# A change to a kernel

A Trainium2 kernel in raw Bass. Each change is traced through the code before it is run; then its result is given, and at the end why.

## The inputs

From the reference program:

~~~python
kernel_name = 'mk_flamingo_gated_d1_seqx_r4_c9df8a'
~~~

The reference program's inputs, by name, type and shape:

~~~text
x: float32 [16, 128, 1024]
ctx_4096: float32 [16, 128, 1024]
g_xattn: float32 [1]
g_ffn: float32 [1]
L0_xattn_Wq: float32 [1024, 1024]
L0_xattn_bq: float32 [1024]
L0_xattn_Wk: float32 [1024, 1024]
L0_xattn_bk: float32 [1024]
L0_xattn_Wv: float32 [1024, 1024]
L0_xattn_bv: float32 [1024]
L0_xattn_interference: float32 [16, 4, 4]
L0_xattn_amp: float32 [1]
L0_xattn_Wo: float32 [1024, 1024]
L0_xattn_bo: float32 [1024]
L0_ffn_W_org: float32 [1024, 1024]
L0_ffn_lora_down: float32 [8, 1024, 64]
L0_ffn_lora_up: float32 [8, 64, 1024]
L0_ffn_lora_keys: float32 [8, 128]
L0_ffn_Wq: float32 [128, 1024]
~~~

## The kernel

This version passes the check below. Parts that the changes do not touch are left out, as marked.

~~~python
from contextlib import ExitStack
import concourse.bass as bass
from concourse import mybir
F32 = mybir.dt.float32
F32R = mybir.dt.float32r
ALU = mybir.AluOpType
ACT = mybir.ActivationFunctionType
AX = mybir.AxisListType
P = 128
EPS = 1e-5
class Job:
    def __init__(self, pe, dve, act=None, reads=0, pe_wait=None, act_wait=None, dve_wait=None,
                 act_pre=None, dve_pre=None):
        self.pe, self.dve, self.act, self.reads = pe, dve, act, reads
        self.pe_wait, self.act_wait, self.dve_wait = pe_wait, act_wait, dve_wait
        self.act_pre, self.dve_pre = act_pre, dve_pre
class Line:
    def __init__(self, banks, filled, scaled, emptied):
        self.banks, self.jobs = banks, []
        self.filled, self.scaled, self.emptied = filled, scaled, emptied
    def add(self, job):
        self.jobs.append(job)
        return len(self.jobs)
    def bank(self, n):
        return self.banks[n % len(self.banks)]
    def wait_filled(self, eng, end):
        eng.wait_ge(self.filled, sum(1 for job in self.jobs[:end] if job.pe))
    def run_tensor(self, pe):
        ring = len(self.banks)
        for n, job in enumerate(self.jobs):
            need = max(n + 1 - ring, job.reads, 0)
            if job.pe:
                if need:
                    pe.wait_ge(self.emptied, need)
                if job.pe_wait:
                    job.pe_wait(pe)
                job.pe(self.bank(n)).then_inc(self.filled, 1)
    def run_scalar(self, act):
        for n, job in enumerate(self.jobs):
# ... lines 40 to 47 left out
    def run_vector(self, dve):
        scaled = 0
        for n, job in enumerate(self.jobs):
            if job.dve_pre:
                job.dve_pre(dve)
            if job.act:
                scaled += 1
                dve.wait_ge(self.scaled, scaled)
            else:
                self.wait_filled(dve, n + 1)
            if job.dve_wait:
                job.dve_wait(dve)
            job.dve(self.bank(n)).then_inc(self.emptied, 1)
def build(nc, x, ctx_cols, g_xattn, g_ffn, wq, wk, wv, biases, interference, amp, wo_rows, bo,
          w_org_rows, down_rows, lora_up, keys_cols, w_key, out):
    NB, S, D = x.shape
    _, NH, NM = interference.shape
    DK = D // (NH * NM)
    HM = NH * NM
    NE, R, _ = lora_up.shape
    NK = w_key.shape[0]
    T = NB * S
    KC = D // P
    GB = 4
    NG = NB // GB
    GT = GB * S
    HALF = 512
    LC = NE * R // P
    STACK = 3 * DK
    KROWS, QROWS = STACK + 2, STACK + 4
    ROWS = 2 * STACK + 2
    OCT = P // DK
    NOCT = HM // OCT
    PAIRS = HM // 2
# ... lines 82 to 84 left out
    k_rows = nc.dram_tensor("k_rows", (NB, NOCT, 2, KROWS, 4 * P), F32, kind="Internal").ap()
    q_rows = nc.dram_tensor("q_rows", (NB, NOCT, 2, QROWS, 4 * P), F32, kind="Internal").ap()
    v_pad = nc.dram_tensor("v_pad", (T, PAIRS * 2 * 32), F32, kind="Internal").ap()
    x_mid = nc.dram_tensor("x_mid", (T, D), F32, kind="Internal").ap()
    top = ExitStack()
    with top:
        def sem(name):
            return top.enter_context(nc.semaphore(name))
        def sb(name, shape, dt=F32, stack=top):
            return stack.enter_context(nc.sbuf_tensor(name, shape, dt))
        def arriving(name, rows, before=0):
            with ExitStack() as overlaid:
                if before:
                    sb(f"{name}_before", [P, before], stack=overlaid)
                tile = sb(name, [P, rows, D], stack=overlaid)
            return [tile[:, j, :] for j in range(rows)]
        banks = [top.enter_context(nc.psum_tensor(f"bank{i}", [P, HALF], F32)) for i in range(8)]
# ... lines 102 to 111 left out
        def split_hi(hi, bank_ap, **kw):
            return nc.scalar.activation(hi, bank_ap, ACT.Copy, **kw)
        def split_lo(lo, bank_ap, hi):
            return nc.vector.tensor_tensor(lo, bank_ap, hi.bitcast(F32), ALU.subtract)
# ... lines 116 to 124 left out
        def half_place(place, i, width):
            part = place[:, i * KC // 2:(i + 1) * KC // 2, :]
            return part.rearrange("p a (b c) -> p (a b) c", c=width)
        tin = arriving("tin", 2)
        with ExitStack() as overlaid:
            h_lo = sb("h_lo", [P, LC, GT], F32R, overlaid)
        first_q = sb("first_q", [ROWS, 2, 4, P], F32R)
        first_k, second_k = (sb(n, [ROWS, 4, P], F32R) for n in ("first_k", "second_k"))
        KQ = 6
        s_kq = [sem(f"s_kq{i}") for i in range(KQ)]
        def load_kq(sp, o, k_tile, q_tile, landed):
            b, c = o // NOCT, o % NOCT
            k_flat = k_rows[b, c].rearrange("a r f -> (a r) f")
            q_flat = q_rows[b, c].rearrange("a r f -> (a r) f")
            sp.dma_start(k_tile[:].rearrange("r p t -> r (p t)").bitcast(F32), k_flat[0:ROWS, :]).then_inc(landed, 16)
            sp.dma_start(q_tile[0:KROWS, 0].rearrange("r p t -> r (p t)").bitcast(F32),
                         q_flat[0:KROWS, :]).then_inc(landed, 16)
            sp.dma_start(q_tile[STACK:ROWS, 1].rearrange("r p t -> r (p t)").bitcast(F32),
                         q_flat[KROWS:2 * KROWS, :]).then_inc(landed, 16)
        proj = ExitStack()
        w0_hi, w0_lo = (sb(n, [P, KC, D], F32R, proj) for n in ("w0_hi", "w0_lo"))
        mix = sb("mix", [P, KC, P], stack=proj)
        bias_mixed = sb("bias_mixed", [P, 2, KC], stack=proj)
        bv_row = sb("bv_row", [P, D], stack=proj)
        bcol = sb("bcol", [P, 3, KC], stack=proj)
        NRAW = 3
        raw = [sb(f"raw{i}", [P, D], F32, proj) for i in range(NRAW)]
# ... lines 152 to 161 left out
            def _(sp):
                with nc.allow_non_contiguous_dma(reason="a few hundred small elements"):
                    sp.dma_start(jrow[:], interference).then_inc(s_in, 16)
                    sp.dma_start(amp_col[:], amp.partition_broadcast(P)).then_inc(s_in, 16)
                    sp.dma_start(raw[0][:], wk[0:P, :]).then_inc(s_raw[0], 16)
                    sp.dma_start(graw[:, 0:1], g_xattn.partition_broadcast(P)).then_inc(s_gate, 16)
                    sp.dma_start(graw[:, 1:2], g_ffn.partition_broadcast(P)).then_inc(s_gate, 16)
                    sp.dma_start(bcol[:], biases).then_inc(s_bias, 16)
                for i in range(2):
                    sp.dma_start(tin[i], ctx_cols[i]).then_inc(s_tin[i], 16)
                for i in range(1, NRAW):
                    sp.dma_start(raw[i][:], wk[i * P:(i + 1) * P, :]).then_inc(s_raw[i], 16)
                sp.wait_ge(s_bias, 16)
            @block.gpsimd
            def _(pool):
                pool.memset(ident[:], 0.0).then_inc(s_id, 1)
                pool.wait_ge(s_id, 1)
                pool.affine_select(out=ident[:], in_=ident[:], compare_op=ALU.not_equal, fill=1.0, base=0,
                                   pattern=[[-1, P]], channel_multiplier=1).then_inc(s_id, 1)
            @block.scalar
            def _(act):
                act.wait_ge(s_gate, 2 * 16)
                act.activation(gates[:], graw[:], ACT.Tanh).then_inc(s_g, 1)
            @block.vector
            def _(dve):
                dve.wait_ge(s_id, 2)
                dve.tensor_reduce(group[:], ident[:].rearrange("p (g f) -> p g f", f=NM), AX.X, ALU.add)
                dve.tensor_reduce(side[:], ident[:].rearrange("p (g h f) -> p h g f", h=2, f=DK), AX.XY, ALU.add)
                dve.tensor_reduce(same[:], ident[:].rearrange("p (g f) -> p f g", f=NM), AX.X, ALU.add)
                dve.wait_ge(s_in, 2 * 16)
                link(dve.tensor_scalar(jrow[:], jrow[:], amp_col[:, 0:1], 0.1, ALU.mult, ALU.mult))
                link(dve.tensor_tensor(jrow[:], jrow[:], same[:].unsqueeze(1).to_broadcast([P, NH, NM]), ALU.add))
                by_head = mix[:].rearrange("r c (a d h x) -> r c h x a d", a=2, d=DK, h=2)
                for c in range(KC):
                    for h2 in range(2):
                        dve.tensor_tensor(
                            by_head[:, c, h2],
                            jrow[:, 2 * c + h2, :].rearrange("r (x a) -> r x a", a=2).unsqueeze(3).to_broadcast([P, 2, 2, DK]),
                            group[:, h2 * DK:(h2 + 1) * DK].unsqueeze(1).unsqueeze(1).to_broadcast([P, 2, 2, DK]), ALU.mult)
# ... lines 201 to 216 left out
            def release(self, slot, end):
                self.last[slot] = end
        def mixed_chunk(line, ring, w, c, w_hi, w_lo, reads=0):
# ... lines 220 to 235 left out
        def split_chunk(line, ring, src, hi, lo, reads=0):
# ... lines 237 to 246 left out
        def transpose_jobs(line, tile, wait, hi, lo, sums=None):
# ... lines 248 to 276 left out
            def vector_stages(self, n, tile, landed):
                def first_half(dve):
                    if n:
                        dve.wait_ge(self.s_done, n)
                    landed(dve)
                    dve.bn_stats(self.stats[:, 0, :], tile[:, 0:HALF])
                def variance(dve):
                    link(dve.bn_stats(self.stats[:, 1, :], tile[:, HALF:D]))
                    link(dve.bn_aggr(self.mv[:], self.stats[:]))
                    dve.tensor_scalar(self.mv[:, 1:2], self.mv[:, 1:2], EPS, None, ALU.add).then_inc(self.s_stat, 1)
                def inverse(dve):
                    dve.wait_ge(self.s_root, n + 1)
                    inverse_root(dve, self.mv[:, 1:2], self.root[:], self.rstd[:], self.tmp[:])
                def normalise(dve):
                    dve.tensor_scalar(tile[:], tile[:], self.mv[:, 0:1], self.rstd[:, 0:1],
                                      ALU.subtract, ALU.mult).then_inc(self.s_done, 1)
                return first_half, variance, inverse, normalise
# ... lines 294 to 298 left out
            def scalar_step(self, n):
                def pre(act):
                    act.wait_ge(self.s_stat, n + 1)
                    act.activation(self.root[:], self.mv[:, 1:2], ACT.Sqrt).then_inc(self.s_root, 1)
                return pre
            def done(self, n):
                return lambda eng: eng.wait_ge(self.s_done, n + 1)
        def run_phase(block, line, plan, stores_end=None):
            @block.sync
            def _(sp):
                for _, step in sorted(plan, key=lambda e: e[0]):
                    step(sp)
                if stores_end:
                    stores_end(sp)
            @block.tensor
            def _(pe):
                line.run_tensor(pe)
            @block.scalar
            def _(act):
                line.run_scalar(act)
            @block.vector
            def _(dve):
                line.run_vector(dve)
        def new_line(tag):
            return Line(banks, sem(f"s_filled_{tag}"), sem(f"s_scaled_{tag}"), sem(f"s_emptied_{tag}"))
        with proj, ExitStack() as st, nc.Block() as block:
            cT_hi, cT_lo, odd_hi, odd_lo = (
                half_place(place, i, P).rearrange("p (i k) c -> p i k c", i=GB)
                for place in (place_a, place_b) for i in range(2))
            wv_hi, wv_lo, wo_hi, wo_lo = place_b, place_c, place_a, place_c
            stage_hi = [sb(f"stage_hi{i}", [P, GT], F32R, st) for i in range(2)]
            stage_lo = [sb(f"stage_lo{i}", [P, GT], F32R, st) for i in range(2)]
            v_out = [sb(f"v_out{i}", [P, PAIRS // 2, 2, 32], F32, st) for i in range(2)]
            spare = v_out[1][:].rearrange("p q a d -> p (q a d)")
            norm = LayerNorm("x", st)
            s_stage = [sem(f"s_stage{i}") for i in range(2)]
# ... lines 335 to 338 left out
            def x_place(g):
                return (cT_hi, cT_lo) if g % 2 == 0 else (odd_hi, odd_lo)
# ... lines 341 to 471 left out
            def wk_chunk(c):
                wk_end[c] = mixed_chunk(line, ring, wk, c, w0_hi, w0_lo)
# ... lines 474 to 510 left out
            def wo_chunk(c, previous):
                split_chunk(line, ring, wo_rows[c * P:(c + 1) * P, :], wo_hi[:, c, :], wo_lo[:, c, :], reads=previous)
            for g in range(NG):
                for c in range(KC):
# ... lines 515 to 522 left out
                    if (g, c) == (NG - 1, 0):
# ... lines 524 to 528 left out
                        def store_rows(sp):
# ... lines 530 to 534 left out
                            for i in range(2):
                                sp.dma_start(q_all[:, (at + 2 * i) * width:(at + 2 * i + 2) * width], zeros).then_inc(s_rows, 16)
                            sp.dma_start(k_all[:, at * width:(at + 2) * width], ones).then_inc(s_rows, 16)
                        plan.append((len(line.jobs) + 0.65, store_rows))
                    if (g, c) == (NG - 1, 1):
                        def zero_first(dve):
                            line.wait_filled(dve, t_end[2 * NB - 1])
                            dve.memset(first_q[:].bitcast(F32), 0.0).then_inc(s_cleared, 1)
                        job.dve_pre = zero_first
                        def load_first_oct(sp):
                            sp.wait_ge(s_cleared, 1)
                            sp.wait_ge(s_rows, 3 * 16)
                            sp.wait_ge(s_stage[0], 96 * (NG * KC // 2 + 1))
                            load_kq(sp, 0, first_k, first_q, s_kq[0])
                        plan.append((len(line.jobs) + 0.7, load_first_oct))
                if g == NG - 2:
                    free_places = len(line.jobs)
            wo_chunk(KC - 1, free_places)
            def stores_end(sp):
                for i in range(2):
                    sp.wait_ge(s_stage[i], 96 * NG * KC)
                    sp.wait_ge(s_vst[i], 16 * NB)
            run_phase(block, line, plan, stores_end)
        wo_hi, wo_lo = place_a, place_c
        dn_hi, dn_lo = (half_place(place_b, i, NE * R) for i in range(2))
        v_place = [sb(f"v_place{i}", [P, 2 * D]) for i in range(2)]
        with ExitStack() as overlaid:
            dn_raw = [sb(f"dn_raw{i}", [P, NE * R], F32, overlaid) for i in range(2)]
            bo_row = sb("bo_row", [P, D], F32, overlaid)
        h_tiles = arriving("h_hi_first", 2)
        h_hi = sb("h_hi", [P, LC, GT], F32R)
        yin, raw_d = ([v_place[i][:, j * D:(j + 1) * D] for j in range(2)] for i in range(2))
        first_y = yin + h_tiles
        s_raw_d = [sem(f"s_raw_d{i}") for i in range(2)]
        with ExitStack() as st, nc.Block() as block:
            q_in = [first_q] + [sb(f"q_in{i}", [ROWS, 2, 4, P], F32R, st) for i in range(1, KQ)]
            k_in = [first_k, second_k] + [sb(f"k_in{i}", [ROWS, 4, P], F32R, st) for i in range(2, KQ)]
            v_in = [v[:].rearrange("p (q a d) -> p q a d", a=2, d=32) for v in v_place]
            NPT = 5
            probT = [sb(f"probT{i}", [P, 2, 2, 2, P], F32, st) for i in range(NPT)]
            NS = 3
# ... lines 576 to 582 left out
            oT_lo = [sb(f"oT_lo{i}", [P, 4, P], F32R, st) for i in range(2)]
            xb = [sb(f"xb{i}", [P, D], F32, st) for i in range(2)]
            gated = sb("gated", [P, HALF], F32, st)
            one_bank, two_bank, v_bank, o_bank = (banks[2 * i:2 * i + 2] for i in range(4))
            norm = LayerNorm("c", st)
            s_first = [sem(f"s_first{i}") for i in range(GB)]
            s_neg = [sem(f"s_neg{i}") for i in range(KQ)]
# ... lines 590 to 596 left out
                sem(n) for n in ("s_one", "s_part", "s_fold", "s_max", "s_nhi", "s_nlo", "s_two", "s_exp", "s_pv", "s_s0",
                                 "s_sum", "s_o0", "s_o", "s_turn", "s_rec", "s_inv", "s_n", "s_ohi", "s_olo", "s_proj",
                                 "s_y", "s_x2", "s_bo", "s_bog", "s_xbo", "s_dhi", "s_dlo"))
            OCTS, HALVES = NB * NOCT, 2 * NB
            LAG = 3
            FIRST_V, O_LAG = 4 + LAG, 9
            SLOTS = FIRST_V + 4 * (HALVES - 1) + O_LAG + 8
            def half_at(s, lag):
                h, rest = divmod(s - FIRST_V - lag, 4)
                return h if rest == 0 and 0 <= h < HALVES else None
            def proj_at(s):
                h, j = divmod(s - FIRST_V - O_LAG, 4)
                if not 0 <= h < HALVES or j == 3:
                    return []
                return [(h, i // 4, i % 4) for i in ((0, 1, 2, 3, 4, 5, 6, 7)[8 * j // 3:8 * (j + 1) // 3])]
            NORMS = [((2, 0, 1, 3)[j], OCTS + LAG + 1 + 4 * j) for j in range(GB)]
            def dn_at(s):
                h = half_at(s, 2)
                return h // 2 - 1 if h is not None and h % 2 and 0 <= h // 2 - 1 < KC else None
            @block.sync
            def _(sp):
                def load_oct(o):
                    if 0 < o < KQ:
                        sp.wait_ge(s_zero[o % 2], (o + 1) // 2)
                    if o >= KQ:
                        sp.wait_ge(s_two, 2 * (o - KQ) + 2)
                    if o:
                        load_kq(sp, o, k_in[o % KQ], q_in[o % KQ], s_kq[o % KQ])
                def place_max(o):
                    sp.wait_ge(s_nlo, o + 1)
                    sp.dma_start(q_in[o % KQ][STACK:KROWS].rearrange("r a p (b t) -> r (a p b) t", t=32).bitcast(F32),
                                 neg[o % NS][:].bitcast(F32)).then_inc(s_neg[o % KQ], 16)
                def load_dn(n):
                    if n >= 2:
                        sp.wait_ge(s_dlo, n - 1)
                    sp.dma_start(dn_raw[n % 2][:], down_rows[n * P:(n + 1) * P, :]).then_inc(s_dn[n % 2], 16)
                def load_first(i):
                    if i == 0:
                        sp.wait_ge(s_pv, HALVES - 2)
                    if i == 2:
                        sp.wait_ge(s_dlo, KC)
                        for j in range(4):
                            sp.wait_ge(s_x2st[j % 2][j // 2], 2 * 16)
                    sp.dma_start(first_y[i], x_mid[i * P:(i + 1) * P, :]).then_inc(s_first[i], 16)
                for o in range(1, LAG):
                    load_oct(o)
                for s in range(SLOTS):
                    if 1 <= s <= OCTS:
                        place_max(s - 1)
                    if s + LAG < OCTS:
                        load_oct(s + LAG)
                    if s == 0:
                        sp.dma_start(bo_row[:], bo.partition_broadcast(P)).then_inc(s_bo, 16)
                    if s == FIRST_V + 4 * (HALVES - 3) + 1:
                        for i in (2, 0, 1):
                            load_first(i)
                    if s == FIRST_V + 4 * (HALVES - 1) + 9:
                        sp.wait_ge(s_xbo, 2 * NB)
                        load_first(3)
                        sp.wait_ge(s_pv, HALVES)
                        sp.dma_start(raw_d[0][0:NK, 0:NE], keys_cols).then_inc(s_raw_d[0], 16)
                        sp.dma_start(raw_d[1], w_key).then_inc(s_raw_d[1], 16)
                    n = dn_at(s + 6)
                    if n is not None:
                        load_dn(n)
                for i in range(4):
                    sp.wait_ge(s_x2st[i % 2][i // 2], 16 * (NB // 2))
            @block.tensor
            def _(pe):
                def project(h, out, c):
                    b, k, slot = h // 2, 4 * (h % 2) + c, h % 2
                    cols = slice(out * HALF, (out + 1) * HALF)
                    if out == 0 and c == 0:
                        pe.wait_ge(s_olo, h + 1)
                    if c == 0 and h % 2 == 0 and b:
                        pe.wait_ge(s_y, 2 * (b - 1) + out + 1)
                    hi, lo = oT_hi[slot], oT_lo[slot]
                    pe.matmul(o_bank[out][:], hi[:, c, :], wo_hi[:, k, cols], start=(k == 0), stop=False)
                    pe.matmul(o_bank[out][:], hi[:, c, :], wo_lo[:, k, cols], start=False, stop=False)
                    last = pe.matmul(o_bank[out][:], lo[:, c, :], wo_hi[:, k, cols], start=False, stop=(k == KC - 1))
                    if c == 3:
                        last.then_inc(s_proj, 1)
                def fold(o):
                    if o < OCTS:
                        pe.wait_ge(s_part, 2 * o + 2)
                        pe.transpose(one_bank[0][0:32, 0:P], part[o % NS][:].rearrange("k a p b -> k (a p b)"),
                                     ident[:]).then_inc(s_fold, 1)
                for s in range(SLOTS):
                    work = proj_at(s)
                    if s < OCTS:
                        slot = s % KQ
                        pe.wait_ge(s_kq[slot], 48 * (s // KQ + 1))
                        for p in range(4):
                            if s and p == 0:
                                pe.wait_ge(s_max, s)
                            dst = one_bank[p // 2][:].rearrange("k (a p q) -> k a p q", a=2, p=2)[:, :, p % 2, :]
                            last = pe.matmul(dst, k_in[slot][:, p, :], q_in[slot][:, :, p, :], start=True, stop=True,
                                             skip_group_check=True)
                            if p % 2:
                                last.then_inc(s_one, 1)
                    h = half_at(s, 0)
                    if h is not None:
                        b = h // 2
                        pe.wait_ge(s_exp, 8 * h + 8)
                        pe.wait_ge(s_v[b % 2][h % 2], 16 * (b // 2 + 1))
                        if h:
                            pe.wait_ge(s_o, h)
                        for i in range(4):
                            o = 4 * h + i
                            for a in range(2):
                                for p in range(4):
                                    last = pe.matmul(
                                        v_bank[a][32 * p:32 * p + 32, i * P:(i + 1) * P],
                                        v_in[b % 2][:, 4 * (o % NOCT) + p, a, :], probT[o % NPT][:, p // 2, a, p % 2, :],
                                        start=True, stop=True, skip_group_check=True)
                        last.then_inc(s_pv, 1)
                        fold(s)
                    for part_of in work[:(len(work) + 1) // 2]:
                        project(*part_of)
                    o = s - LAG
                    if 0 <= o < OCTS:
                        slot = o % KQ
                        pe.wait_ge(s_neg[slot], 16 * (o // KQ + 1))
                        for p in range(4):
                            if o and p % 2 == 0:
                                pe.wait_ge(s_exp, 2 * o - 1 + p // 2)
                            dst = two_bank[p // 2][:].rearrange("k (a p q) -> k a p q", a=2, p=2)[:, :, p % 2, :]
                            last = pe.matmul(dst, k_in[slot][:, p, :], q_in[slot][:, :, p, :], start=True, stop=True,
                                             skip_group_check=True)
                            if p % 2:
                                last.then_inc(s_two, 1)
                    if h is None:
                        fold(s)
                    for part_of in work[(len(work) + 1) // 2:]:
                        project(*part_of)
            @block.scalar
            def _(act):
                def gate(b, out):
                    act.wait_ge(s_proj, 4 * b + 2 + out + 1)
                    if b or out:
                        act.wait_ge(s_x2, 2 * b + out)
                    act.activation(gated[:], o_bank[out][:], ACT.Copy, scale=gates[:, 0:1]).then_inc(s_y, 1)
# ... lines 739 to 747 left out
                    cols = slice(out * HALF, (out + 1) * HALF)
                    act.wait_ge(s_x2, 2 * b + out + 1)
                    act.dma_start(x_mid[b * P:(b + 1) * P, cols], xb[b % 2][:, cols]).then_inc(s_x2st[b % 2][out], 16)
                for s in range(SLOTS):
                    h = half_at(s, O_LAG + 4)
                    if h is not None and h % 2:
                        gate(h // 2, 1)
# ... lines 755 to 802 left out
                            norm.scalar_step(n)(act)
            @block.vector
            def _(dve):
                for i in range(1, KQ, 2):
                    dve.memset(q_in[i][:].bitcast(F32), 0.0).then_inc(s_zero[1], 1)
                for s in range(SLOTS):
                    if s < OCTS:
                        at = s % NS
                        for i in range(2):
                            dve.wait_ge(s_one, 2 * s + i + 1)
                            dve.tensor_reduce(part[at][:, :, 2 * i:2 * i + 2, :].rearrange("k a p b -> k a (p b)"),
                                              one_bank[i][:].rearrange("k (a b t) -> k a b t", a=2, t=32), AX.X, ALU.max,
                                              negate=True, apply_transpose=True).then_inc(s_part, 1)
                        dve.wait_ge(s_fold, s + 1)
                        if s >= NS:
                            dve.wait_ge(s_nlo, s - NS + 1)
                        dve.tensor_reduce(negmax[at][:], one_bank[0][0:32, 0:P].rearrange("c (i q) -> c q i", i=4), AX.X,
                                          ALU.min).then_inc(s_max, 1)
                    if s == 1:
                        dve.wait_ge(s_bo, 16)
                        dve.tensor_scalar(bo_row[:], bo_row[:], gates[:, 0:1], None, ALU.mult).then_inc(s_bog, 1)
                    h = half_at(s, 4)
                    if h is not None:
                        dve.wait_ge(s_rec, 2 * h + 2)
                        if h:
                            dve.wait_ge(s_n, h)
                        dve.transpose(inv[:], rec[:].unsqueeze(3).to_broadcast([P, HALF // 32, 2, DK])).then_inc(s_inv, 1)
                    h = half_at(s, 1)
                    if h is not None:
                        dve.wait_ge(s_s0, h + 1)
                        dve.scalar_tensor_tensor(out=raw_s[:], in0=v_bank[0][:], scalar=side[:, 1:2], in1=raw_s[:],
                                                 op0=ALU.mult, op1=ALU.add).then_inc(s_sum, 1)
                    h = half_at(s, 2)
                    if h is not None:
                        dve.wait_ge(s_sum, h + 1)
                        dve.transpose(sums_t[:], raw_s[:]).then_inc(s_turn, 1)
                    h = half_at(s, 3)
                    if h is not None:
                        dve.wait_ge(s_turn, h + 1)
                        by_head = sums_t[:].rearrange("p (c a d) -> p c a d", a=2, d=DK)
                        for a in range(2):
                            dve.reciprocal(rec[:, :, a:a + 1], by_head[:, :, 1 - a, 0:1]).then_inc(s_rec, 1)
                        dve.wait_ge(s_o0, h + 1)
                        dve.scalar_tensor_tensor(out=raw_o[:], in0=v_bank[1][:], scalar=side[:, 1:2], in1=raw_o[:],
                                                 op0=ALU.mult, op1=ALU.add).then_inc(s_o, 1)
                    for n, (i, start) in enumerate(NORMS):
                        if start <= s < start + 4:
                            stages = norm.vector_stages(n, first_y[i], lambda dve: dve.wait_ge(s_first[i], 16))
                            stages[s - start](dve)
            @block.gpsimd
            def _(pool):
                for i in range(2, KQ, 2):
                    pool.memset(q_in[i][:].bitcast(F32), 0.0).then_inc(s_zero[0], 1)
                def add_gated(b, out):
                    cols = slice(out * HALF, (out + 1) * HALF)
                    pool.wait_ge(s_y, 2 * b + out + 1)
                    pool.wait_ge(s_xbo, 2 * b + out + 1)
                    pool.tensor_tensor(xb[b % 2][:, cols], xb[b % 2][:, cols], gated[:], ALU.add).then_inc(s_x2, 1)
                def add_bias(b, out):
                    cols = slice(out * HALF, (out + 1) * HALF)
                    if out == 0:
                        pool.wait_ge(s_bog, 1)
                    pool.wait_ge(s_xb[b % 2][out], 16 * (b // 2 + 1))
                    pool.tensor_tensor(xb[b % 2][:, cols], xb[b % 2][:, cols], bo_row[:, cols], ALU.add).then_inc(s_xbo, 1)
                for s in range(SLOTS):
                    if s < OCTS:
                        at = s % NS
                        pool.wait_ge(s_max, s + 1)
                        if s >= NS:
                            pool.wait_ge(s_neg[(s - NS) % KQ], 16 * ((s - NS) // KQ + 1))
                        pool.tensor_copy(neg[at][0:32], negmax[at][:]).then_inc(s_nhi, 1)
                        pool.wait_ge(s_nhi, s + 1)
                        pool.tensor_tensor(neg[at][32:64], negmax[at][:], neg[at][0:32].bitcast(F32),
                                           ALU.subtract).then_inc(s_nlo, 1)
                        pool.wait_ge(s_nlo, s + 1)
                    h = half_at(s, 5)
                    if h is not None:
                        pool.wait_ge(s_inv, h + 1)
                        pool.wait_ge(s_o, h + 1)
                        if h:
                            pool.wait_ge(s_olo, h)
                        pool.tensor_tensor(o_norm[:], raw_o[:], inv[:], ALU.mult).then_inc(s_n, 1)
                    h = half_at(s, 7)
                    if h is not None:
                        pool.wait_ge(s_ohi, h + 1)
                        pool.tensor_tensor(oT_lo[h % 2][:].rearrange("p a b -> p (a b)"), o_norm[:],
                                           oT_hi[h % 2][:].rearrange("p a b -> p (a b)").bitcast(F32),
                                           ALU.subtract).then_inc(s_olo, 1)
                    for out, lag in ((0, O_LAG + 3), (1, O_LAG + 5)):
                        h = half_at(s, lag)
                        if h is not None and h % 2:
                            add_gated(h // 2, out)
                    for out, lag in ((0, 2), (1, 8)):
                        h = half_at(s, lag)
                        if h is not None and h % 2:
                            add_bias(h // 2, out)
                    n = dn_at(s - 1)
                    if n is not None:
                        pool.wait_ge(s_dhi, n + 1)
                        pool.tensor_tensor(dn_lo[:, n, :], dn_raw[n % 2][:], dn_hi[:, n, :].bitcast(F32),
                                           ALU.subtract).then_inc(s_dlo, 1)
        with ExitStack() as st, nc.Block() as block:
# ... lines 905 to 933 left out
            ARRIVAL = [g * GB + i for g in range(NG) for i in ((0, 1, 2, 3) if g % 2 == 0 else (3, 0, 1, 2))]
            OUT_ORDER = [g * GB + i for g in range(NG) for i in ((1, 2, 3, 0) if g % 2 == 0 else (0, 1, 2, 3))]
            def slot_of(b):
                return b % GB + b // GB % 2
# ... lines 938 to 1099 left out
            def stores_end(sp):
                for i in range(2):
                    sp.wait_ge(s_ost[i], 16 * (NB // 2))
            run_phase(block, line, plan, stores_end)
def kernel(**inputs):
# ... lines 1105 to 1108 left out
    def att(name):
        return given["L0_xattn_" + name]
    def ffn(name):
        return given["L0_ffn_" + name]
# ... lines 1113 to 1115 left out
    laid = {
# ... lines 1117 to 1124 left out
        "interference": np.tile(att("interference").transpose(1, 0, 2), (P // parts, 1, 1)),
# ... lines 1126 to 1136 left out
    for name, laid_out in laid.items():
        a = np.ascontiguousarray(laid_out)
        arrays[f"in_{name}"] = a
        args.append(nc.dram_tensor(f"in_{name}", a.shape, mybir.dt.from_np(a.dtype), kind="ExternalInput").ap())
    args.append(nc.dram_tensor("out_x", given["x"].shape, F32, kind="ExternalOutput").ap())
# ... lines 1142 to 1145 left out
~~~

## The check

Each version is built for the chip and then run in the instruction-level simulator with its race detector on. The run must end, and the outputs must be finite and agree with the reference within bounds. A version can fail by a data race, a semaphore race, a deadlock, NaN or inf, wrong values, a read of memory that it has not written, or a refusal by the build. The simulator fills memory that was never written with NaN and refuses most reads of bytes that still belong to an earlier tile.

## Change 1, to the kernel above

~~~diff
--- before.py
+++ after.py
@@ -23,6 +23,8 @@
         return len(self.jobs)
     def bank(self, n):
         return self.banks[n % len(self.banks)]
+    def last_use(self, i):
+        return max(n for n, job in enumerate(self.jobs) if job.pe and n % len(self.banks) == i) + 1
     def wait_filled(self, eng, end):
         eng.wait_ge(self.filled, sum(1 for job in self.jobs[:end] if job.pe))
     def run_tensor(self, pe):
@@ -130,7 +132,15 @@
             h_lo = sb("h_lo", [P, LC, GT], F32R, overlaid)
         first_q = sb("first_q", [ROWS, 2, 4, P], F32R)
         first_k, second_k = (sb(n, [ROWS, 4, P], F32R) for n in ("first_k", "second_k"))
-        KQ = 6
+        with ExitStack() as overlaid:
+            mix = sb("mix", [P, KC, P], stack=overlaid)
+            bv_row = sb("bv_row", [P, D], stack=overlaid)
+            v_out = [sb(f"v_out{i}", [P, PAIRS // 2, 2, 32], F32, overlaid) for i in range(2)]
+        with ExitStack() as overlaid:
+            yin, raw_d = ([sb(f"{n}{i}", [P, D], F32, overlaid)[:] for i in range(2)] for n in ("yin", "raw_d"))
+        early_q = {i: sb(f"early_q{i}", [ROWS, 2, 4, P], F32R) for i in (2, 3, 1)}
+        early_k = {i: sb(f"early_k{i}", [ROWS, 4, P], F32R) for i in (2, 3)}
+        KQ, EARLY = 6, 4
         s_kq = [sem(f"s_kq{i}") for i in range(KQ)]
         def load_kq(sp, o, k_tile, q_tile, landed):
             b, c = o // NOCT, o % NOCT
@@ -143,9 +153,7 @@
                          q_flat[KROWS:2 * KROWS, :]).then_inc(landed, 16)
         proj = ExitStack()
         w0_hi, w0_lo = (sb(n, [P, KC, D], F32R, proj) for n in ("w0_hi", "w0_lo"))
-        mix = sb("mix", [P, KC, P], stack=proj)
         bias_mixed = sb("bias_mixed", [P, 2, KC], stack=proj)
-        bv_row = sb("bv_row", [P, D], stack=proj)
         bcol = sb("bcol", [P, 3, KC], stack=proj)
         NRAW = 3
         raw = [sb(f"raw{i}", [P, D], F32, proj) for i in range(NRAW)]
@@ -321,14 +329,15 @@
                 line.run_vector(dve)
         def new_line(tag):
             return Line(banks, sem(f"s_filled_{tag}"), sem(f"s_scaled_{tag}"), sem(f"s_emptied_{tag}"))
-        with proj, ExitStack() as st, nc.Block() as block:
+        attend = top.enter_context(ExitStack())
+        block = attend.enter_context(nc.Block())
+        with proj, ExitStack() as st:
             cT_hi, cT_lo, odd_hi, odd_lo = (
                 half_place(place, i, P).rearrange("p (i k) c -> p i k c", i=GB)
                 for place in (place_a, place_b) for i in range(2))
             wv_hi, wv_lo, wo_hi, wo_lo = place_b, place_c, place_a, place_c
             stage_hi = [sb(f"stage_hi{i}", [P, GT], F32R, st) for i in range(2)]
             stage_lo = [sb(f"stage_lo{i}", [P, GT], F32R, st) for i in range(2)]
-            v_out = [sb(f"v_out{i}", [P, PAIRS // 2, 2, 32], F32, st) for i in range(2)]
             spare = v_out[1][:].rearrange("p q a d -> p (q a d)")
             norm = LayerNorm("x", st)
             s_stage = [sem(f"s_stage{i}") for i in range(2)]
@@ -539,36 +548,46 @@
                     if (g, c) == (NG - 1, 1):
                         def zero_first(dve):
                             line.wait_filled(dve, t_end[2 * NB - 1])
-                            dve.memset(first_q[:].bitcast(F32), 0.0).then_inc(s_cleared, 1)
+                            for q_tile in (first_q, early_q[2], early_q[3]):
+                                dve.memset(q_tile[:].bitcast(F32), 0.0).then_inc(s_cleared, 1)
                         job.dve_pre = zero_first
-                        def load_first_oct(sp):
-                            sp.wait_ge(s_cleared, 1)
-                            sp.wait_ge(s_rows, 3 * 16)
-                            sp.wait_ge(s_stage[0], 96 * (NG * KC // 2 + 1))
-                            load_kq(sp, 0, first_k, first_q, s_kq[0])
-                        plan.append((len(line.jobs) + 0.7, load_first_oct))
+                    if (g, c) == (NG - 1, 4):
+                        def zero_second(dve):
+                            dve.wait_ge(s_rows, 3 * 16)
+                            dve.memset(early_q[1][:].bitcast(F32), 0.0).then_inc(s_cleared, 1)
+                        job.dve_pre = zero_second
+                    if g == NG - 1 and c >= KC - EARLY:
+                        def load_early(sp, o=c - (KC - EARLY)):
+                            sp.wait_ge(s_cleared, EARLY)
+                            sp.wait_ge(s_stage[o % 2], 96 * ((NG * KC + o) // 2 + 1))
+                            load_kq(sp, o, (first_k, second_k, early_k[2], early_k[3])[o],
+                                    early_q[o] if o else first_q, s_kq[o])
+                        plan.append((len(line.jobs) + 0.7, load_early))
                 if g == NG - 2:
                     free_places = len(line.jobs)
             wo_chunk(KC - 1, free_places)
-            def stores_end(sp):
+            run_phase(block, line, plan)
+            project_line = line
+            def projected(eng):
+                eng.wait_ge(project_line.emptied, len(project_line.jobs))
                 for i in range(2):
-                    sp.wait_ge(s_stage[i], 96 * NG * KC)
-                    sp.wait_ge(s_vst[i], 16 * NB)
-            run_phase(block, line, plan, stores_end)
+                    eng.wait_ge(s_stage[i], 96 * NG * KC)
+                    eng.wait_ge(s_vst[i], 16 * NB)
         wo_hi, wo_lo = place_a, place_c
         dn_hi, dn_lo = (half_place(place_b, i, NE * R) for i in range(2))
-        v_place = [sb(f"v_place{i}", [P, 2 * D]) for i in range(2)]
         with ExitStack() as overlaid:
             dn_raw = [sb(f"dn_raw{i}", [P, NE * R], F32, overlaid) for i in range(2)]
             bo_row = sb("bo_row", [P, D], F32, overlaid)
         h_tiles = arriving("h_hi_first", 2)
         h_hi = sb("h_hi", [P, LC, GT], F32R)
-        yin, raw_d = ([v_place[i][:, j * D:(j + 1) * D] for j in range(2)] for i in range(2))
         first_y = yin + h_tiles
         s_raw_d = [sem(f"s_raw_d{i}") for i in range(2)]
-        with ExitStack() as st, nc.Block() as block:
-            q_in = [first_q] + [sb(f"q_in{i}", [ROWS, 2, 4, P], F32R, st) for i in range(1, KQ)]
-            k_in = [first_k, second_k] + [sb(f"k_in{i}", [ROWS, 4, P], F32R, st) for i in range(2, KQ)]
+        with attend, ExitStack() as st:
+            v_place = [sb(f"v_place{i}", [P, 2 * D], F32, st) for i in range(2)]
+            q_in = [first_q] + [early_q[i] for i in range(1, EARLY)] + [
+                sb(f"q_in{i}", [ROWS, 2, 4, P], F32R, st) for i in range(EARLY, KQ)]
+            k_in = [first_k, second_k] + [early_k[i] for i in range(2, EARLY)] + [
+                sb(f"k_in{i}", [ROWS, 4, P], F32R, st) for i in range(EARLY, KQ)]
             v_in = [v[:].rearrange("p (q a d) -> p q a d", a=2, d=32) for v in v_place]
             NPT = 5
             probT = [sb(f"probT{i}", [P, 2, 2, 2, P], F32, st) for i in range(NPT)]
@@ -583,7 +602,8 @@
             oT_lo = [sb(f"oT_lo{i}", [P, 4, P], F32R, st) for i in range(2)]
             xb = [sb(f"xb{i}", [P, D], F32, st) for i in range(2)]
             gated = sb("gated", [P, HALF], F32, st)
-            one_bank, two_bank, v_bank, o_bank = (banks[2 * i:2 * i + 2] for i in range(4))
+            turn = [(len(project_line.jobs) - 2 + i) % len(banks) for i in range(len(banks))]
+            one_bank, two_bank, v_bank, o_bank = ([banks[i] for i in turn[2 * j:2 * j + 2]] for j in range(4))
             norm = LayerNorm("c", st)
             s_first = [sem(f"s_first{i}") for i in range(GB)]
             s_neg = [sem(f"s_neg{i}") for i in range(KQ)]
@@ -616,12 +636,11 @@
             @block.sync
             def _(sp):
                 def load_oct(o):
-                    if 0 < o < KQ:
-                        sp.wait_ge(s_zero[o % 2], (o + 1) // 2)
-                    if o >= KQ:
+                    if o < KQ:
+                        sp.wait_ge(s_zero[o % 2], 1)
+                    else:
                         sp.wait_ge(s_two, 2 * (o - KQ) + 2)
-                    if o:
-                        load_kq(sp, o, k_in[o % KQ], q_in[o % KQ], s_kq[o % KQ])
+                    load_kq(sp, o, k_in[o % KQ], q_in[o % KQ], s_kq[o % KQ])
                 def place_max(o):
                     sp.wait_ge(s_nlo, o + 1)
                     sp.dma_start(q_in[o % KQ][STACK:KROWS].rearrange("r a p (b t) -> r (a p b) t", t=32).bitcast(F32),
@@ -631,29 +650,28 @@
                         sp.wait_ge(s_dlo, n - 1)
                     sp.dma_start(dn_raw[n % 2][:], down_rows[n * P:(n + 1) * P, :]).then_inc(s_dn[n % 2], 16)
                 def load_first(i):
-                    if i == 0:
-                        sp.wait_ge(s_pv, HALVES - 2)
+                    if i < 2:
+                        sp.wait_ge(s_two, 2 * (OCTS - KQ + i) + 2)
                     if i == 2:
                         sp.wait_ge(s_dlo, KC)
                         for j in range(4):
                             sp.wait_ge(s_x2st[j % 2][j // 2], 2 * 16)
                     sp.dma_start(first_y[i], x_mid[i * P:(i + 1) * P, :]).then_inc(s_first[i], 16)
-                for o in range(1, LAG):
-                    load_oct(o)
+                projected(sp)
                 for s in range(SLOTS):
+                    if EARLY <= s + LAG < OCTS:
+                        load_oct(s + LAG)
                     if 1 <= s <= OCTS:
                         place_max(s - 1)
-                    if s + LAG < OCTS:
-                        load_oct(s + LAG)
                     if s == 0:
                         sp.dma_start(bo_row[:], bo.partition_broadcast(P)).then_inc(s_bo, 16)
-                    if s == FIRST_V + 4 * (HALVES - 3) + 1:
+                    if s == OCTS - KQ + 4 + LAG:
                         for i in (2, 0, 1):
                             load_first(i)
                     if s == FIRST_V + 4 * (HALVES - 1) + 9:
                         sp.wait_ge(s_xbo, 2 * NB)
                         load_first(3)
-                        sp.wait_ge(s_pv, HALVES)
+                        sp.wait_ge(s_two, 2 * OCTS)
                         sp.dma_start(raw_d[0][0:NK, 0:NE], keys_cols).then_inc(s_raw_d[0], 16)
                         sp.dma_start(raw_d[1], w_key).then_inc(s_raw_d[1], 16)
                     n = dn_at(s + 6)
@@ -676,46 +694,30 @@
                     last = pe.matmul(o_bank[out][:], lo[:, c, :], wo_hi[:, k, cols], start=False, stop=(k == KC - 1))
                     if c == 3:
                         last.then_inc(s_proj, 1)
+                def first_pass(o, i):
+                    if o < OCTS:
+                        slot = o % KQ
+                        if i == 1:
+                            pe.wait_ge(s_kq[slot], 48 * (o // KQ + 1))
+                        elif o:
+                            pe.wait_ge(s_max, o)
+                        if o == 0:
+                            pe.wait_ge(project_line.emptied, project_line.last_use(turn[i]))
+                        for p in (2 * i, 2 * i + 1):
+                            dst = one_bank[i][:].rearrange("k (a p q) -> k a p q", a=2, p=2)[:, :, p % 2, :]
+                            last = pe.matmul(dst, k_in[slot][:, p, :], q_in[slot][:, :, p, :], start=True, stop=True,
+                                             skip_group_check=True)
+                        last.then_inc(s_one, 1)
                 def fold(o):
-                    if o < OCTS:
+                    if 0 <= o < OCTS:
                         pe.wait_ge(s_part, 2 * o + 2)
                         pe.transpose(one_bank[0][0:32, 0:P], part[o % NS][:].rearrange("k a p b -> k (a p b)"),
                                      ident[:]).then_inc(s_fold, 1)
-                for s in range(SLOTS):
-                    work = proj_at(s)
-                    if s < OCTS:
-                        slot = s % KQ
-                        pe.wait_ge(s_kq[slot], 48 * (s // KQ + 1))
-                        for p in range(4):
-                            if s and p == 0:
-                                pe.wait_ge(s_max, s)
-                            dst = one_bank[p // 2][:].rearrange("k (a p q) -> k a p q", a=2, p=2)[:, :, p % 2, :]
-                            last = pe.matmul(dst, k_in[slot][:, p, :], q_in[slot][:, :, p, :], start=True, stop=True,
-                                             skip_group_check=True)
-                            if p % 2:
-                                last.then_inc(s_one, 1)
-                    h = half_at(s, 0)
-                    if h is not None:
-                        b = h // 2
-                        pe.wait_ge(s_exp, 8 * h + 8)
-                        pe.wait_ge(s_v[b % 2][h % 2], 16 * (b // 2 + 1))
-                        if h:
-                            pe.wait_ge(s_o, h)
-                        for i in range(4):
-                            o = 4 * h + i
-                            for a in range(2):
-                                for p in range(4):
-                                    last = pe.matmul(
-                                        v_bank[a][32 * p:32 * p + 32, i * P:(i + 1) * P],
-                                        v_in[b % 2][:, 4 * (o % NOCT) + p, a, :], probT[o % NPT][:, p // 2, a, p % 2, :],
-                                        start=True, stop=True, skip_group_check=True)
-                        last.then_inc(s_pv, 1)
-                        fold(s)
-                    for part_of in work[:(len(work) + 1) // 2]:
-                        project(*part_of)
-                    o = s - LAG
+                def second_pass(o):
                     if 0 <= o < OCTS:
                         slot = o % KQ
+                        if o == 0:
+                            pe.wait_ge(project_line.emptied, len(project_line.jobs))
                         pe.wait_ge(s_neg[slot], 16 * (o // KQ + 1))
                         for p in range(4):
                             if o and p % 2 == 0:
@@ -725,10 +727,36 @@
                                              skip_group_check=True)
                             if p % 2:
                                 last.then_inc(s_two, 1)
-                    if h is None:
-                        fold(s)
-                    for part_of in work[(len(work) + 1) // 2:]:
+                def values(h):
+                    b = h // 2
+                    pe.wait_ge(s_exp, 8 * h + 8)
+                    pe.wait_ge(s_v[b % 2][h % 2], 16 * (b // 2 + 1))
+                    if h:
+                        pe.wait_ge(s_o, h)
+                    for i in range(4):
+                        o = 4 * h + i
+                        for a in range(2):
+                            for p in range(4):
+                                last = pe.matmul(
+                                    v_bank[a][32 * p:32 * p + 32, i * P:(i + 1) * P],
+                                    v_in[b % 2][:, 4 * (o % NOCT) + p, a, :], probT[o % NPT][:, p // 2, a, p % 2, :],
+                                    start=True, stop=True, skip_group_check=True)
+                    last.then_inc(s_pv, 1)
+                for s in range(SLOTS):
+                    work, h = proj_at(s), half_at(s, 0)
+                    first_pass(s, 1)
+                    if h is not None:
+                        values(h)
+                        fold(s - 1)
+                        second_pass(s - LAG)
+                    else:
+                        second_pass(s - LAG)
+                        for part_of in work[:1]:
+                            project(*part_of)
+                        fold(s - 1)
+                    for part_of in work[1:]:
                         project(*part_of)
+                    first_pass(s, 0)
             @block.scalar
             def _(act):
                 def gate(b, out):
@@ -748,6 +776,7 @@
                     cols = slice(out * HALF, (out + 1) * HALF)
                     act.wait_ge(s_x2, 2 * b + out + 1)
                     act.dma_start(x_mid[b * P:(b + 1) * P, cols], xb[b % 2][:, cols]).then_inc(s_x2st[b % 2][out], 16)
+                projected(act)
                 for s in range(SLOTS):
                     h = half_at(s, O_LAG + 4)
                     if h is not None and h % 2:
@@ -803,19 +832,21 @@
                             norm.scalar_step(n)(act)
             @block.vector
             def _(dve):
-                for i in range(1, KQ, 2):
-                    dve.memset(q_in[i][:].bitcast(F32), 0.0).then_inc(s_zero[1], 1)
+                def partial_max(o, i):
+                    dve.wait_ge(s_one, 2 * o + 2 - i)
+                    dve.tensor_reduce(part[o % NS][:, :, 2 * i:2 * i + 2, :].rearrange("k a p b -> k a (p b)"),
+                                      one_bank[i][:].rearrange("k (a b t) -> k a b t", a=2, t=32), AX.X, ALU.max,
+                                      negate=True, apply_transpose=True).then_inc(s_part, 1)
+                project_line.wait_filled(dve, len(project_line.jobs))
+                dve.memset(q_in[5][:].bitcast(F32), 0.0).then_inc(s_zero[1], 1)
                 for s in range(SLOTS):
                     if s < OCTS:
-                        at = s % NS
-                        for i in range(2):
-                            dve.wait_ge(s_one, 2 * s + i + 1)
-                            dve.tensor_reduce(part[at][:, :, 2 * i:2 * i + 2, :].rearrange("k a p b -> k a (p b)"),
-                                              one_bank[i][:].rearrange("k (a b t) -> k a b t", a=2, t=32), AX.X, ALU.max,
-                                              negate=True, apply_transpose=True).then_inc(s_part, 1)
-                        dve.wait_ge(s_fold, s + 1)
-                        if s >= NS:
-                            dve.wait_ge(s_nlo, s - NS + 1)
+                        partial_max(s, 1)
+                    if 1 <= s <= OCTS:
+                        at = (s - 1) % NS
+                        dve.wait_ge(s_fold, s)
+                        if s > NS:
+                            dve.wait_ge(s_nlo, s - NS)
                         dve.tensor_reduce(negmax[at][:], one_bank[0][0:32, 0:P].rearrange("c (i q) -> c q i", i=4), AX.X,
                                           ALU.min).then_inc(s_max, 1)
                     if s == 1:
@@ -849,10 +880,12 @@
                         if start <= s < start + 4:
                             stages = norm.vector_stages(n, first_y[i], lambda dve: dve.wait_ge(s_first[i], 16))
                             stages[s - start](dve)
+                    if s < OCTS:
+                        partial_max(s, 0)
             @block.gpsimd
             def _(pool):
-                for i in range(2, KQ, 2):
-                    pool.memset(q_in[i][:].bitcast(F32), 0.0).then_inc(s_zero[0], 1)
+                project_line.wait_filled(pool, len(project_line.jobs))
+                pool.memset(q_in[4][:].bitcast(F32), 0.0).then_inc(s_zero[0], 1)
                 def add_gated(b, out):
                     cols = slice(out * HALF, (out + 1) * HALF)
                     pool.wait_ge(s_y, 2 * b + out + 1)
@@ -865,16 +898,16 @@
                     pool.wait_ge(s_xb[b % 2][out], 16 * (b // 2 + 1))
                     pool.tensor_tensor(xb[b % 2][:, cols], xb[b % 2][:, cols], bo_row[:, cols], ALU.add).then_inc(s_xbo, 1)
                 for s in range(SLOTS):
-                    if s < OCTS:
-                        at = s % NS
-                        pool.wait_ge(s_max, s + 1)
-                        if s >= NS:
-                            pool.wait_ge(s_neg[(s - NS) % KQ], 16 * ((s - NS) // KQ + 1))
+                    if 1 <= s <= OCTS:
+                        at = (s - 1) % NS
+                        pool.wait_ge(s_max, s)
+                        if s > NS:
+                            pool.wait_ge(s_neg[(s - 1 - NS) % KQ], 16 * ((s - 1 - NS) // KQ + 1))
                         pool.tensor_copy(neg[at][0:32], negmax[at][:]).then_inc(s_nhi, 1)
-                        pool.wait_ge(s_nhi, s + 1)
+                        pool.wait_ge(s_nhi, s)
                         pool.tensor_tensor(neg[at][32:64], negmax[at][:], neg[at][0:32].bitcast(F32),
                                            ALU.subtract).then_inc(s_nlo, 1)
-                        pool.wait_ge(s_nlo, s + 1)
+                        pool.wait_ge(s_nlo, s)
                     h = half_at(s, 5)
                     if h is not None:
                         pool.wait_ge(s_inv, h + 1)
~~~

### Trace

1. Hunks in order.
- `Line.last_use(i)`: last PE job on bank i, plus one.
- `mix`, `bv_row`, `v_out` move into an overlay scope; `yin`/`raw_d` take the same addresses, and `early_q`/`early_k` follow there. `EARLY = 4`.
- One `nc.Block`, held by `attend`, now spans projection and attention; the end-of-block barrier is gone.
- `zero_first` clears `first_q`, `early_q[2]`, `early_q[3]`; `zero_second` clears `early_q[1]`; `load_early` loads octs 0..3 on SP.
- `stores_end` becomes `projected(eng)`, run on SP and ACT.
- `v_place`, `q_in`, `k_in` rebuilt; `turn` permutes the PSUM banks.
- SP: `load_oct` and `load_first` waits altered, `load_oct` moved before `place_max`.
- PE: `first_pass(o, i)`, `second_pass`, `values`; the first pass is split, bank 1 at the start of a slot, bank 0 at its end; `fold(s - 1)` is one slot later.
- DVE: `partial_max(s, 1)` first in a slot, the `negmax` reduce for s-1 next, `partial_max(s, 0)` last. Pool: `neg` work shifted one slot.

2. Overlay sizes. `v_place` is `[P, 2 * D]` and is viewed as pairs of 2 x 32, and with KC*P = D and D = 2*HALF = 1024, PAIRS is 32, HM 64, DK 16, STACK 48, ROWS 98. `mix` is 8*128*4 = 4096 B, `bv_row` 4096, each `v_out` 16*2*32*4 = 4096: 16 KiB. `early_q` 2, 3, 1 are 4096 each and `early_k` 2, 3 are 2048 each: also 16 KiB. So, if allocation follows stack order, `early_q[2]` lies on `mix`, `early_q[3]` on `bv_row`, `early_q[1]` on `v_out[0]`, and `early_k` on `v_out[1]`.

3. Is `v_out[1]` still being read (for the row stores) when `early_k[2]` loads? `load_early` waits `s_cleared >= 4`; the fourth increment is `zero_second`, which waits `s_rows >= 3 * 16`. That line closes it for the row stores. Whether `s_rows` also follows the last V store out of `v_out[0]` depends on the omitted body of `store_rows`; it stays undecided, as do the last readers of `mix` and `bv_row`.

4. Do the early loads see the stored rows? With eight chunks per group, o = 0 waits `s_stage[0] >= 96 * (NG*8/2 + 1)` and o = 1 the same count on `s_stage[1]`; o = 2, 3 need 96 more on each. These match alternating stages at 96 each, the rule of the removed oct-0 wait. The steps are emitted at c = 4..7. Consistent.

5. Banks at the handover. L jobs give `turn[0] = (L-2)%8`, `turn[1] = (L-1)%8`. `first_pass(0, i)` waits `emptied >= last_use(turn[i])`. `emptied` rises once per job on DVE, and DVE first waits for `scaled` where ACT takes part, so both readers are finished. `second_pass(0)` waits for all L jobs. `max` has an entry for each bank as long as the projection used it. The handover banks are ordered.

6. Counts in the split first pass. PE increments `s_one` in the order (0,1), (0,0), (1,1), (1,0): 1, 2, 3, 4. `partial_max(o, i)` waits `2 * o + 2 - i`: (0,1) waits 1, (0,0) waits 2, (1,1) waits 3. They agree. `fold(0)` at s = 1 waits `s_part >= 2`, both parts of oct 0. DVE at s = 1 waits `s_fold >= 1` and raises `s_max` to 1. Reuse of `negmax`: s = 4 waits `s_nlo >= 1`, oct 0, the previous user of slot 0. Correct.

7. What protects bank 0? `first_pass(1, 0)` waits `s_max >= 1`, after the reduce read the folded `one_bank[0]`. The earlier `partial_max(0, 0)` was covered by `fold(0)`'s `s_part >= 2`. Closed.

8. What protects bank 1 against being overwritten before `partial_max(o-1, 1)` has read it? Formerly the `s_max` wait preceded all four matmuls of the next oct. Now `i == 1` takes only `pe.wait_ge(s_kq[slot], 48 * (o // KQ + 1))`. Middle trip, o = 10: before `first_pass(10, 1)`, PE ran `first_pass(9, 0)`, which waited `s_max >= 9`. DVE makes that increment in slot 9 after issuing `partial_max(9, 1)`; the Trainium skill describes the VectorE queue as strict FIFO with a drain between ops, so the read has ended. Octs 2 onward, including the last, are covered this way.

9. First trips by hand. PE, s = 0: `first_pass(0, 1)` waits `s_kq[0] >= 48` and `emptied`, writes `one_bank[1]`, `s_one` = 1. `half_at(0, 0)` is None, `second_pass(-3)` does nothing, `proj_at(0)` is empty, `fold(-1)` does nothing. `first_pass(0, 0)` has o = 0, so `elif o` is false: no `s_max` wait, only `emptied`; `s_one` = 2. PE, s = 1: `first_pass(1, 1)` waits `s_kq[1] >= 48` alone and writes `one_bank[1]`. The reader of that bank is `partial_max(0, 1)` on DVE, which starts at `s_one >= 1` and increments `s_part` to 1. PE waits on `s_part` first in `fold(0)`, after this write.

10. Could `s_kq[1]` give the order? Oct 1 is loaded by `load_early` in the projection plan; it waits `s_cleared` and `s_stage[1]`, both raised by projection work. SP's attention code comes later. Nothing there waits for `partial_max(0, 1)`. Could `emptied` give it? Those increments all precede DVE's attention code. DVE even has a wait for `filled` and the memset of `q_in[5]` before that read. So no chain orders the read of `one_bank[1]` by DVE with PE's second write of the same bank, on any schedule. This is both an overwrite of unread scores and a PE/VectorE access to one bank, which the skill's PSUM page reports as a collision that the hardware does not arbitrate.

11. Deadlock? At s = 3 SP's `load_oct(6)` waits `s_two >= 2`; `second_pass(0)` at PE slot 3 needs `s_neg[0]`, from `place_max(0)` at SP slot 1. At s = 4 `load_oct(7)` needs `place_max(1)`, issued at slot 2. No cycle shows.

12. Lesser places. Pool's memset of `q_in[4]` and DVE's of `q_in[5]` wait for `filled` only, not for the stage stores or `emptied`; whether their addresses meet live projection buffers is not summed here. A second registration of an engine on one `Block` rests on builder behaviour the Trainium skill does not state.

13. Forecast. The unordered pair in steps 9 and 10 exists on every schedule at the second oct, and needs no omitted line. Wrong values could follow, but the race detector should meet the pair first. A race on the reused projection buffers is possible and would carry the same letter. The expected failure is a data race on `one_bank[1]`.

Verdict before the run: it fails with a data race (chance of passing: 6 in 100).

### Result

The version failed with a data race.

~~~text
PsumBankConflict: PSUM bank conflict (core 0): DVE READ(bank2) and the earlier PE WRITE(bank2) both use PSUM bank 2, partitions 0-31, and nothing orders them: the earlier instruction is PE instruction #2646 and engine DVE is only synchronized with PE instructions through #2642.
Prior Instruction I-5842 :  PE Matmult out=[dt.float32@bank2_set+128:[[512, 128], [256, 2], [1, 128]]] in=[dt.float32r@early_q1_set+384:[[1024, 98], [512, 2], [1, 128]], dt.float32r@second_k_set+384:[[512, 98], [1, 128]]] start_tensor_calc=True stop_tensor_calc=True tile_size=(128, 128) tile_position=(0, 0)  update:S[s_one]++1
Current Instruction I-10908 : DVE TensorReduce wait:S[s_one]>=1 out=[dt.float32@part0_set+8:[[32, 128], [16, 2], [1, 8]]] in=[dt.float32@bank2_set:[[512, 128], [32, 16], [1, 32]]] op=AluOpType.max axis=AxisListType.X apply_transpose=True negate=True  update:S[s_part]++1
~~~

## Trying a fix

Steps 9 and 10 found it. PE #2646 is oct 1's `first_pass(1, 1)`, reading `early_q1` and `second_k`; DVE I-10908 is `partial_max(0, 1)`, synchronized only through #2642. The repair must make PE wait for that reader's `s_part` increment, number `2 * o - 1`.

~~~diff
--- before.py
+++ after.py
@@ -700,4 +700,6 @@
                         if i == 1:
                             pe.wait_ge(s_kq[slot], 48 * (o // KQ + 1))
+                            if o:
+                                pe.wait_ge(s_part, 2 * o - 1)
                         elif o:
                             pe.wait_ge(s_max, o)
~~~

`partial_max(o - 1, 1)` raises `s_part` to `2 * o - 1` and needs only `s_one >= 2 * o - 1`, which PE has already issued, so no cycle arises. From oct 2 on, the earlier `s_max` wait already implies it. The split pass stays. The remaining risk is a hidden race on the reused projection buffers, whose addresses and last readers rest partly on left-out lines. Chance of passing: 82 in 100.

The patched version passed the check.

The pass confirms the missing order in the simulator; the patched version was not run on a chip. The patch cures the fault: DVE's read now precedes PE's rewrite. The wait adds order for oct 1 alone, giving up only the unsafe overlap there, and the split pass stays. The forecast's "needs only" leaves out DVE's queue order: before oct 0's read it also passes `project_line.wait_filled`, whose PE jobs precede this pass.

## Why change 1 failed

The rule, from the code and the message: one engine's write to a bank and quadrant must be ordered after another engine's last read of that bank and quadrant. Before the change, `pe.wait_ge(s_max, s)` stood before all four matmuls, and `s_max` followed both partial reduces.

A chip could be harmed too: DVE can reduce the wrong oct's scores, and an overlapping PE write and VectorE read of one bank and quadrant raises `PSUM_COLLISION` and mostly returns wrong data.

The trace in hindsight. The forecast was right. Step 9 decided it, with step 10 ruling out `s_kq[1]` and `emptied` as an order. Step 8's limit also holds on recount: oct 1 alone lacked the order. Steps 2 and 3 rested partly on assumed allocation order and the omitted `store_rows`; step 12 rested on addresses not summed and builder behaviour. The patched version keeps those lines, and its pass shows no fault from them in the simulator.

To carry over. When work that one wait guarded is split into separately issued passes, check the readers of each buffer, here each PSUM bank, against the next write, above all on the first trips, where an `if o` skips the wait that covers later ones.
